# A change to a kernel

A Trainium2 kernel in raw Bass. Each change is traced through the code before it is run; then its result is given, and at the end why.

## The inputs

From the reference program:

~~~python
kernel_name = 'mk_dlrm_tower_d1_rec_r8_7016a3'
~~~

The reference program's inputs, by name, type and shape:

~~~text
dense_ctx: float32 [1024, 16]
ids: int32 [1024, 39]
tbl_0: float32 [1250, 16]
tbl_1: float32 [1000, 16]
tbl_2: float32 [12500, 16]
tbl_3: float32 [1250, 16]
tbl_4: float32 [125000, 16]
tbl_5: float32 [12500, 16]
tbl_6: float32 [1250, 16]
tbl_7: float32 [1250, 16]
tbl_8: float32 [1250, 16]
tbl_9: float32 [1250, 16]
tbl_10: float32 [1000, 16]
tbl_11: float32 [1250, 16]
tbl_12: float32 [1000, 16]
tbl_13: float32 [125000, 16]
tbl_14: float32 [1000, 16]
tbl_15: float32 [125000, 16]
tbl_16: float32 [1250, 16]
tbl_17: float32 [1250, 16]
tbl_18: float32 [12500, 16]
tbl_19: float32 [125000, 16]
tbl_20: float32 [12500, 16]
tbl_21: float32 [12500, 16]
tbl_22: float32 [1250, 16]
tbl_23: float32 [1000, 16]
tbl_24: float32 [1250, 16]
tbl_25: float32 [1000, 16]
tbl_26: float32 [1250, 16]
tbl_27: float32 [125000, 16]
tbl_28: float32 [12500, 16]
tbl_29: float32 [1000, 16]
tbl_30: float32 [1000, 16]
tbl_31: float32 [1000, 16]
tbl_32: float32 [12500, 16]
tbl_33: float32 [1250, 16]
tbl_34: float32 [1250, 16]
tbl_35: float32 [125000, 16]
tbl_36: float32 [125000, 16]
tbl_37: float32 [1250, 16]
tbl_38: float32 [1000, 16]
W_top1: float32 [272, 512]
b_top1: float32 [512]
W_top2: float32 [512, 256]
b_top2: float32 [256]
W_top3: float32 [256, 1]
L0_rec_w0: float32 [39, 39, 128]
L0_rec_w1: float32 [39, 64, 128]
L0_rec_w2: float32 [39, 64, 128]
L0_rec_b0: float32 [128]
L0_rec_b1: float32 [128]
L0_rec_b2: float32 [128]
~~~

## The kernel

This version passes the check below.

~~~python
from contextlib import ExitStack
import concourse.bass as bass
from concourse import mybir
F32 = mybir.dt.float32
F32R = mybir.dt.float32r
I32 = mybir.dt.int32
ALU = mybir.AluOpType
ACT = mybir.ActivationFunctionType
AX_X = mybir.AxisListType.X
P = 128
FIELDS = 39
DIM = 16
BATCH = 1024
SIZE = 128
HALF = SIZE // 2
TILE = 512
SAMPLES = TILE // DIM
TILES = BATCH // SAMPLES
GROUPS = P // FIELDS
GP = GROUPS * FIELDS
SLOTS = -(-SAMPLES // GROUPS)
LAST_SLOTS = SAMPLES - (GROUPS - 1) * SLOTS
ROTATIONS = FIELDS // 2 + 1
C0 = -(-ROTATIONS // GROUPS)
C0_ROWS = [FIELDS * min(GROUPS, ROTATIONS - GROUPS * c) for c in range(C0)]
C1 = -(-FIELDS // 2)
C1_ROWS = [P] * C1
UNIT = 4
NATIVE, OWN, POOL, STACKED = range(4)
UNITS = {
    "0a": (OWN, 0, 3), "0b": (NATIVE, 3, C0),
    "1a": (NATIVE, 12, 16), "1b": (POOL, 0, 4), "1c": (OWN, 8, 12), "1d": (POOL, 4, 8),
    "1e": (NATIVE, 16, C1 - 1), "1s": (STACKED, C1 - 1, C1),
    "2a": (NATIVE, 12, 16), "2b": (POOL, 0, 4), "2c": (NATIVE, 8, 12), "2d": (POOL, 4, 8),
    "2e": (NATIVE, 16, C1 - 1), "2s": (STACKED, C1 - 1, C1),
}
SPLIT = [3, 12, 8]
SPREAD = {u[1]: UNITS[u][1:] for u in ("1a", "1b", "1c", "1d")}
SPREAD["e"] = (16, C1)
START, END = "start", "end"
FORMED = (["0a", "0b", "1a", "1b", "1c", "1d", "1e"],
          ["0a", "0b", "2a", "2b", "2c", "2d", "1a", "1b", "2e", "1c", "1d", "1e"],
          ["2a", "2b", "2c", "2d", "2e"])
HIGHS = (["0a", "1b", "1c", "1d", "1s"],
         ["0a", "2b", "2d", "1b", "2s", "1c", "1d", "1s"],
         ["2b", "2d", "2s"])
OWN_LOWS = (["0a", "1c", "1s"],
            ["0a", "2s", "1c", "1s"],
            ["2s"])
POOL_LOWS = (["1b", "1d"],
             ["2b", "2d", "1b", "1d"],
             ["2b", "2d"])
TAKEN = (["0b", "0a", "1a", "1b", "1c", "1e", "1d", "1s"],
         ["0b", "0a", "2a", "2c", "2b", "1a", "2d", "2e", "2s", "1b", "1c", "1e", "1d", "1s"],
         ["2a", "2c", "2b", "2d", "2e", "2s"])
RING = 4
POOL_RING = 2
def count(steps, t, unit=None, kinds=range(4), ago=0):
    start, turn, end = steps
    def of_kinds(units):
        return sum(UNITS[u][0] in kinds for u in units)
    def upto(units):
        return of_kinds(units[:units.index(unit) + 1]) if unit else 0
    if t is START:
        return upto(start)
    if t is END:
        return of_kinds(start) + of_kinds(turn) * (TILES - 1 - ago) + upto(turn if ago else end)
    return of_kinds(start) + upto(turn) - of_kinds(turn) * ago + t * of_kinds(turn)
def slot(t, unit):
    return (count(FORMED, t if t is START or t is END else 0, unit) - 1) % RING
assert len(FORMED[1]) % RING == 0
assert [UNITS[u][0] for u in FORMED[0][1 - RING:]] == [UNITS[u][0] for u in FORMED[1][1 - RING:]]
H1 = 512
H2 = 256
CTX = 16
M1 = H1 // P
M2 = H2 // P
BANK = 512
NH = BATCH // BANK
def tower(nc, table, ids, offsets, ctx_t, w0a, w0b, w1, w2, b0, b1, b2, wt1, bt1, wt2, bt2, wt3, out):
    with ExitStack() as ctx:
        def sb(name, shape, dt=F32):
            return ctx.enter_context(nc.sbuf_tensor(name, shape, dt))
        def sem(name):
            return ctx.enter_context(nc.semaphore(name))
        x0_dram = nc.dram_tensor("x0_rows", [TILES, 2 * FIELDS, TILE], F32, kind="Internal").ap()
        ids_sb = sb("ids_sb", [GP, TILES * SLOTS], I32)
        offsets_sb = sb("offsets_sb", [GP, SLOTS], I32)
        rows_sb = sb("rows_sb", [GP, SLOTS], I32)
        gathered = sb("gathered", [GP, SLOTS * DIM])
        leaving = sb("leaving", [GP, SLOTS * DIM])
        x0_rep = sb("x0_rep", [GP, TILE])
        x0_rot = sb("x0_rot", [GP, C0, TILE])
        x0_spread = sb("x0_spread", [P, C1, TILE])
        prod = sb("prod", [P, RING, UNIT, TILE])
        own_hi = sb("own_hi", [P, UNIT, TILE], F32R)
        own_lo = sb("own_lo", [P, UNIT, TILE], F32R)
        pool_hi = sb("pool_hi", [P, POOL_RING, UNIT, TILE], F32R)
        pool_lo = sb("pool_lo", [P, POOL_RING, UNIT, TILE], F32R)
        stacked = sb("stacked", [P, TILE], F32R)
        direct01 = sb("direct01", [P, TILE])
        direct2 = sb("direct2", [P, TILE])
        w0_sb = sb("w0_sb", [GP, C0, SIZE])
        w1_sb = sb("w1_sb", [P, C1 - 1 - SPLIT[1], SIZE])
        w2_sb = sb("w2_sb", [P, C1 - 1 - SPLIT[2], SIZE])
        w0_hi = sb("w0_hi", [GP, SPLIT[0], SIZE], F32R)
        w0_lo = sb("w0_lo", [GP, SPLIT[0], SIZE], F32R)
        w1_hi = sb("w1_hi", [P, SPLIT[1], SIZE], F32R)
        w1_lo = sb("w1_lo", [P, SPLIT[1], SIZE], F32R)
        w2_hi = sb("w2_hi", [P, SPLIT[2], SIZE], F32R)
        w2_lo = sb("w2_lo", [P, SPLIT[2], SIZE], F32R)
        ws_hi = sb("ws_hi", [P, 2, SIZE], F32R)
        ws_lo = sb("ws_lo", [HALF, 2, SIZE], F32R)
        b0_sb = sb("b0_sb", [P, 1])
        b1_sb = sb("b1_sb", [P, 1])
        b2_sb = sb("b2_sb", [P, 1])
        z = sb("z", [P, 2, BATCH])
        ctx_sb = sb("ctx_sb", [CTX, BATCH])
        wt1_sb = sb("wt1_sb", [P, 2, H1])
        wt1c_sb = sb("wt1c_sb", [CTX, H1])
        wt2_sb = sb("wt2_sb", [P, M1, H2])
        wt3_sb = sb("wt3_sb", [P, M2])
        bt1_sb = sb("bt1_sb", [P, M1])
        bt2_sb = sb("bt2_sb", [P, M2])
        def staged(slot, rows, chunks):
            return prod[0:rows, slot, :, :].rearrange("p u n -> p (u n)")[:, 0:chunks * SIZE].rearrange(
                "p (c s) -> p c s", s=SIZE)
        w1_staged, w2_staged, w0b_staged = staged(0, P, SPLIT[1]), staged(1, P, SPLIT[2]), staged(2, GP, C0)
        ws_staged = staged(3, P, 2)
        spread_flat = x0_spread[:, :, :].rearrange("p c n -> p (c n)")
        h1 = spread_flat[:, 0:M1 * BATCH].rearrange("p (m n) -> p m n", m=M1)
        h2 = spread_flat[:, M1 * BATCH:(M1 + M2) * BATCH].rearrange("p (m n) -> p m n", m=M2)
        y = spread_flat[0:1, (M1 + M2) * BATCH:(M1 + M2 + 1) * BATCH]
        ps = ctx.enter_context(nc.psum_tensor("ps", [P, 8, BANK], F32))
        ps0, ps1, ps2 = (ps[:, i, :] for i in range(3))
        rep_ps = ps[0:GP, 3, :]
        x1 = ps[:, 4, :]
        x2 = ps[:, 5, :]
        ids_loaded = sem("ids_loaded")
        rows_ready = sem("rows_ready")
        rows_seen = sem("rows_seen")
        tile_gathered = sem("tile_gathered")
        leaving_ready = sem("leaving_ready")
        x0_written = sem("x0_written")
        rep_loaded = sem("rep_loaded")
        rep_ready = sem("rep_ready")
        rot_loaded = sem("rot_loaded")
        spread_loaded = {letter: sem("spread_loaded_" + letter) for letter in SPREAD}
        w0_loaded = sem("w0_loaded")
        w0b_loaded = sem("w0b_loaded")
        w0b_zeroed = sem("w0b_zeroed")
        w0_ready = sem("w0_ready")
        w1_loaded = sem("w1_loaded")
        w2_loaded = sem("w2_loaded")
        ws_loaded = sem("ws_loaded")
        whi_ready = sem("whi_ready")
        wlo_ready = sem("wlo_ready")
        biases_loaded = sem("biases_loaded")
        top_loaded = sem("top_loaded")
        prod_ready = sem("prod_ready")
        hi_ready = sem("hi_ready")
        own_lo_ready = sem("own_lo_ready")
        pool_lo_ready = sem("pool_lo_ready")
        used = {NATIVE: sem("native_used"), OWN: sem("own_used"), POOL: sem("pool_used"),
                STACKED: sem("stacked_used")}
        x1_ready = sem("x1_ready")
        x2_ready = sem("x2_ready")
        direct0_ready = sem("direct0_ready")
        direct1_ready = sem("direct1_ready")
        direct2_ready = sem("direct2_ready")
        sum01_done = sem("sum01_done")
        sum2_done = sem("sum2_done")
        h1_done = sem("h1_done")
        h1_ready = sem("h1_ready")
        h2_done = sem("h2_done")
        h2_ready = sem("h2_ready")
        y_done = sem("y_done")
        y_ready = sem("y_ready")
        out_written = sem("out_written")
        def x0_rows(t, first, pattern):
            return bass.AP(tensor=x0_dram.tensor, offset=t * (2 * FIELDS * TILE) + first, ap=pattern)
        block = ctx.enter_context(nc.Block())
        @block.gpsimd
        def _(pool):
            def low_parts(t, unit):
                _, first, end = UNITS[unit]
                i = POOL_LOWS[0 if t is START else 1].index(unit) % POOL_RING
                pool.wait_ge(hi_ready, count(HIGHS, t, unit))
                nc.gpsimd.tensor_tensor(pool_lo[:, i, 0:end - first, :], prod[:, slot(t, unit), 0:end - first, :],
                                        pool_hi[:, i, 0:end - first, :].bitcast(F32), ALU.subtract
                                        ).then_inc(pool_lo_ready, 1)
            def look_up(t):
                nc.gpsimd.tensor_tensor(rows_sb[:], ids_sb[:, bass.ds(t * SLOTS, SLOTS)], offsets_sb[:],
                                        ALU.add).then_inc(rows_ready, 1)
                pool.wait_ge(rows_ready, t + 1)
                pool.sem_inc(rows_seen, 1)
            def gather(first, end):
                for j in range(first, end):
                    nc.gpsimd.indirect_dma_start(
                        gathered[:, DIM * j:DIM * (j + 1)], None, table[:, :],
                        bass.IndirectOffsetOnAxis(ap=rows_sb[:, j:j + 1], axis=0),
                    ).then_inc(tile_gathered, 16)
            pool.wait_ge(ids_loaded, 32)
            look_up(0)
            gather(0, SLOTS)
            pool.wait_ge(leaving_ready, 1)
            look_up(1)
            gather(0, SLOTS)
            low_parts(START, "1b")
            pool.wait_ge(leaving_ready, 2)
            look_up(2)
            gather(0, 2)
            low_parts(START, "1d")
            gather(2, SLOTS)
            with pool.Fori(0, TILES - 3) as t:
                low_parts(t, "2b")
                pool.wait_ge(leaving_ready, t + 3)
                look_up(t + 3)
                gather(0, 1)
                low_parts(t, "2d")
                low_parts(t, "1b")
                gather(1, 3)
                low_parts(t, "1d")
                gather(3, SLOTS)
            with pool.Fori(TILES - 3, TILES - 1) as t:
                for unit in POOL_LOWS[1]:
                    low_parts(t, unit)
            for unit in POOL_LOWS[2]:
                low_parts(END, unit)
        @block.sync
        def _(sp):
            def group(g):
                return slice(FIELDS * g, FIELDS * (g + 1)), -(-(ROTATIONS - g) // GROUPS)
            sp.dma_start(ids_sb[:], ids).then_inc(ids_loaded, 16)
            sp.dma_start(offsets_sb[:], offsets).then_inc(ids_loaded, 16)
            for g in range(GROUPS):
                rows, n = group(g)
                sp.dma_start(w0_sb[rows, 0:n, :], w0a[g::GROUPS].rearrange("c i s -> i c s")).then_inc(w0_loaded, 16)
            sp.wait_ge(w0b_zeroed, 1)
            for g in range(GROUPS):
                rows, n = group(g)
                first = 1 if g == 0 else 0
                sp.dma_start(w0b_staged[rows, first:n, :],
                             w0b[g + GROUPS * first::GROUPS].rearrange("c i s -> i c s")).then_inc(w0b_loaded, 16)
            for i, w, w_staged, w_sb, loaded in ((1, w1, w1_staged, w1_sb, w1_loaded),
                                                 (2, w2, w2_staged, w2_sb, w2_loaded)):
                whole = w[0:(C1 - 1) * P, :].rearrange("(c p) s -> p c s", p=P)
                sp.dma_start(w_staged, whole[:, 0:SPLIT[i], :]).then_inc(loaded, 16)
                sp.dma_start(w_sb[:, :, :], whole[:, SPLIT[i]:, :]).then_inc(loaded, 16)
                for g in range(2):
                    sp.dma_start(ws_staged[HALF * g:HALF * (g + 1), i - 1, :], w[(C1 - 1) * P:, :]).then_inc(ws_loaded, 16)
            for b, b_sb in ((b0, b0_sb), (b1, b1_sb), (b2, b2_sb)):
                sp.dma_start(b_sb[:], b.rearrange("(s a) -> s a", a=1)).then_inc(biases_loaded, 16)
            def write_x0(tile):
                sp.wait_ge(leaving_ready, tile + 1)
                for r in reversed(range(GROUPS)):
                    n = DIM * (SLOTS if r < GROUPS - 1 else LAST_SLOTS)
                    sp.dma_start(x0_rows(tile, r * SLOTS * DIM, [[TILE, FIELDS], [FIELDS * TILE, 2], [1, n]]),
                                 leaving[FIELDS * r:FIELDS * (r + 1), 0:n].unsqueeze(1).to_broadcast([FIELDS, 2, n])
                                 ).then_inc(x0_written, 16)
            def load_rotations(t):
                for g in range(GROUPS):
                    rows, _ = group(g)
                    sp.dma_start(x0_rep[rows, :], x0_rows(t, 0, [[TILE, FIELDS], [1, TILE]])).then_inc(rep_loaded, 16)
                for g in range(GROUPS):
                    rows, n = group(g)
                    sp.dma_start(x0_rot[rows, 0:n, :],
                                 x0_rows(t, g * TILE, [[TILE, FIELDS], [GROUPS * TILE, n], [1, TILE]])
                                 ).then_inc(rot_loaded, 16)
            def load_spread(t, letter):
                c, end = SPREAD[letter]
                for g in (1, 0):
                    n = min(end, (FIELDS - g + 1) // 2) - c
                    sp.dma_start(x0_spread[HALF * g:HALF * (g + 1), c:c + n, :],
                                 x0_rows(t, (2 * c + g) * TILE, [[0, HALF], [2 * TILE, n], [1, TILE]])
                                 ).then_inc(spread_loaded[letter], 16)
                if end == C1:
                    sp.dma_start(x0_spread[HALF:P, end - 1, :], x0_rows(t, (FIELDS - 1) * TILE, [[0, HALF], [1, TILE]])
                                 ).then_inc(spread_loaded[letter], 16)
            def reload_spread(t, letter):
                sp.wait_ge(prod_ready, count(FORMED, t, "2" + letter))
                load_spread(t + 1, letter)
            def reload_rotations(t, turn, ahead):
                sp.wait_ge(prod_ready, count(FORMED, turn, "0b"))
                sp.wait_ge(x0_written, 16 * GROUPS * t + 16 * GROUPS * (ahead + 1))
                load_rotations(t + ahead)
            write_x0(0)
            sp.wait_ge(x0_written, 16 * GROUPS)
            load_rotations(0)
            for letter in SPREAD:
                load_spread(0, letter)
            write_x0(1)
            for dst, src in ((ctx_sb[:], ctx_t),
                             (wt1_sb[:], wt1[0:2 * P, :].rearrange("(c p) n -> p c n", p=P)),
                             (wt1c_sb[:], wt1[2 * P:, :]),
                             (wt2_sb[:], wt2.rearrange("(c p) n -> p c n", p=P)),
                             (wt3_sb[:], wt3), (bt1_sb[:], bt1), (bt2_sb[:], bt2)):
                sp.dma_start(dst, src).then_inc(top_loaded, 16)
            reload_rotations(0, START, 1)
            def reload(t):
                for letter in "abcd":
                    reload_spread(t, letter)
                write_x0(t + 2)
                reload_spread(t, "e")
                reload_rotations(t, t, 2)
            with sp.Fori(0, TILES - 2) as t:
                reload(t)
            for letter in SPREAD:
                reload_spread(TILES - 2, letter)
            sp.wait_ge(y_ready, NH)
            sp.dma_start(out.rearrange("b a -> a b"), y).then_inc(out_written, 16)
            sp.wait_ge(out_written, 16)
        @block.vector
        def _(dve):
            dve.sem_inc(sum01_done, 1)
            dve.sem_inc(sum2_done, 1)
            nc.vector.memset(w0b_staged[:, 0, :], 0.0).then_inc(w0b_zeroed, 1)
            dve.wait_ge(w0_loaded, 16 * GROUPS)
            dve.wait_ge(w0b_loaded, 16 * GROUPS)
            nc.vector.tensor_tensor(w0_sb[:, 0:C0 - 1, :], w0_sb[:, 0:C0 - 1, :], w0b_staged[:, 0:C0 - 1, :],
                                    ALU.add).then_inc(w0_ready, 1)
            rows = C0_ROWS[C0 - 1]
            nc.vector.tensor_tensor(w0_sb[0:rows, C0 - 1, :], w0_sb[0:rows, C0 - 1, :], w0b_staged[0:rows, C0 - 1, :],
                                    ALU.add).then_inc(w0_ready, 1)
            for i, (w, w_hi, w_lo) in enumerate(((w0_sb[:, 0:SPLIT[0], :], w0_hi, w0_lo),
                                                 (w1_staged, w1_hi, w1_lo), (w2_staged, w2_hi, w2_lo),
                                                 (ws_staged[0:HALF], ws_hi[0:HALF], ws_lo))):
                dve.wait_ge(whi_ready, i + 1)
                nc.vector.tensor_tensor(w_lo[:], w, w_hi[:].bitcast(F32), ALU.subtract).then_inc(wlo_ready, 1)
            dve.wait_ge(wlo_ready, 4)
            def products(t, unit, chunk_rows, left, right):
                units = FORMED[0] if t is START else FORMED[1] + FORMED[2 if t is END else 1]
                place = len(units) - 1 - units[::-1].index(unit) - RING
                if place >= 0:
                    holder = units[place]
                    ago = int(t is not START and place < len(FORMED[1]))
                    if UNITS[holder][0] == NATIVE:
                        dve.wait_ge(used[NATIVE], count(TAKEN, t, holder, [NATIVE], ago))
                    elif UNITS[holder][0] == OWN:
                        dve.wait_ge(own_lo_ready, count(OWN_LOWS, t, holder, ago=ago))
                    else:
                        dve.wait_ge(pool_lo_ready, count(POOL_LOWS, t, holder, ago=ago))
                    if holder[1] == "e":
                        dve.wait_ge(own_lo_ready, count(OWN_LOWS, t, holder[0] + "s", ago=ago))
                _, first, end = UNITS[unit]
                end += unit[1] == "e"
                full = sum(chunk_rows[c] == chunk_rows[0] for c in range(first, end))
                for c, m in ((first, full), (first + full, end - first - full)):
                    if m:
                        rows = chunk_rows[c]
                        last = nc.vector.tensor_tensor(prod[0:rows, slot(t, unit), c - first:c - first + m, :],
                                                       left(rows, c, m), right(rows, c, m), ALU.mult)
                last.then_inc(prod_ready, 1)
            def low_parts(t, unit, rows=P):
                _, first, end = UNITS[unit]
                dve.wait_ge(hi_ready, count(HIGHS, t, unit))
                nc.vector.tensor_tensor(own_lo[0:rows, 0:end - first, :], prod[0:rows, slot(t, unit), 0:end - first, :],
                                        own_hi[0:rows, 0:end - first, :].bitcast(F32), ALU.subtract
                                        ).then_inc(own_lo_ready, 1)
            def stacked_low_parts(t, unit):
                dve.wait_ge(hi_ready, count(HIGHS, t, unit))
                nc.vector.tensor_tensor(stacked[HALF:P, :], prod[HALF:P, slot(t, unit[0] + "e"), UNIT - 1, :],
                                        stacked[HALF:P, :].bitcast(F32), ALU.subtract).then_inc(own_lo_ready, 1)
            def same(x):
                return lambda rows, c, m: x[0:rows, :].unsqueeze(1).to_broadcast([rows, m, TILE])
            def chunks_of(x):
                return lambda rows, c, m: x[0:rows, c:c + m, :]
            def layer0(t, tile):
                dve.wait_ge(rep_ready, tile + 1)
                dve.wait_ge(rot_loaded, 16 * GROUPS * (tile + 1))
                for unit in ("0a", "0b"):
                    products(t, unit, C0_ROWS, chunks_of(x0_rot), same(rep_ps))
                low_parts(t, "0a", GP)
            def form(t, tile, unit, x):
                if x is x1:
                    letter = unit[1]
                    dve.wait_ge(spread_loaded[letter], (48 if letter == "e" else 32) * (tile + 1))
                products(t, unit, C1_ROWS, chunks_of(x0_spread), same(x))
            def sum_dims(z_out, src):
                return nc.vector.tensor_reduce(z_out, src.rearrange("p (b d) -> p b d", d=DIM), AX_X, ALU.add)
            def sum01(t):
                dve.wait_ge(direct0_ready, t + 1)
                dve.wait_ge(direct1_ready, t + 1)
                sum_dims(z[:, 0, bass.ds(t * SAMPLES, SAMPLES)], direct01[:, :]).then_inc(sum01_done, 1)
            def sum2(t):
                dve.wait_ge(direct2_ready, t + 2)
                sum_dims(z[:, 1, bass.ds(t * SAMPLES, SAMPLES)], direct2[:, :]).then_inc(sum2_done, 1)
            layer0(START, 0)
            dve.wait_ge(x1_ready, 2)
            for unit in ("1a", "1b", "1c", "1d"):
                form(START, 0, unit, x1)
            low_parts(START, "1c")
            form(START, 0, "1e", x1)
            stacked_low_parts(START, "1s")
            dve.wait_ge(pool_lo_ready, 1)
            with dve.Fori(0, TILES - 1) as t:
                layer0(t, t + 1)
                dve.wait_ge(x2_ready, 2 * (t + 1))
                for unit in ("2a", "2b", "2c", "2d"):
                    form(t, t, unit, x2)
                sum01(t)
                dve.wait_ge(x1_ready, 2 * (t + 2))
                form(t, t + 1, "1a", x1)
                form(t, t + 1, "1b", x1)
                form(t, t, "2e", x2)
                form(t, t + 1, "1c", x1)
                stacked_low_parts(t, "2s")
                form(t, t + 1, "1d", x1)
                low_parts(t, "1c")
                form(t, t + 1, "1e", x1)
                sum2(t)
                stacked_low_parts(t, "1s")
            last = TILES - 1
            dve.wait_ge(x2_ready, 2 * TILES)
            for unit in ("2a", "2b", "2c", "2d", "2e"):
                form(END, last, unit, x2)
            stacked_low_parts(END, "2s")
            sum01(last)
            sum2(last)
            for n in range(NH):
                dve.wait_ge(y_done, n + 1)
                nc.vector.tensor_copy(y[:, BANK * n:BANK * (n + 1)], ps[0:1, n, :]).then_inc(y_ready, 1)
        @block.tensor
        def _(pe):
            LAYERS = ((C0_ROWS, w0_sb, 0, w0_hi, w0_lo, ps0),
                      (C1_ROWS, w1_sb, SPLIT[1], w1_hi, w1_lo, ps1),
                      (C1_ROWS, w2_sb, SPLIT[2], w2_hi, w2_lo, ps2))
            def contract(t, unit):
                layer = int(unit[0])
                chunk_rows, w_native, native_first, w_hi, w_lo, out_ps = LAYERS[layer]
                of_layer = [u for u in TAKEN[0 if t is START else 2 if t is END else 1] if u[0] == unit[0]]
                start, stop = unit == of_layer[0], unit == of_layer[-1]
                kind, first, end = UNITS[unit]
                if kind == NATIVE:
                    pe.wait_ge(prod_ready, count(FORMED, t, unit))
                elif kind == POOL:
                    pe.wait_ge(pool_lo_ready, count(POOL_LOWS, t, unit))
                else:
                    pe.wait_ge(own_lo_ready, count(OWN_LOWS, t, unit))
                if kind == STACKED:
                    nc.tensor.matmul(out_ps, ws_hi[:, layer - 1, :], stacked[:, :], start=start, stop=False)
                    mm = nc.tensor.matmul(out_ps, ws_lo[:, layer - 1, :], stacked[0:HALF, :], start=False, stop=stop)
                    mm.then_inc(used[STACKED], 1)
                    return
                i = (count(POOL_LOWS, t if t is START or t is END else 0, unit) - 1) % POOL_RING if kind == POOL else 0
                for c in range(first, end):
                    rows = slice(0, chunk_rows[c])
                    begin, finish = start and c == first, stop and c == end - 1
                    if kind == NATIVE:
                        mm = nc.tensor.matmul(out_ps, w_native[rows, c - native_first, :],
                                              prod[rows, slot(t, unit), c - first, :], start=begin, stop=finish)
                    else:
                        hi, lo = ((own_hi[rows, c - first, :], own_lo[rows, c - first, :]) if kind == OWN else
                                  (pool_hi[rows, i, c - first, :], pool_lo[rows, i, c - first, :]))
                        nc.tensor.matmul(out_ps, w_hi[rows, c, :], lo, start=begin, stop=False)
                        nc.tensor.matmul(out_ps, w_lo[rows, c, :], hi, start=False, stop=False)
                        mm = nc.tensor.matmul(out_ps, w_hi[rows, c, :], hi, start=False, stop=finish)
                mm.then_inc(used[kind], 1)
            pe.wait_ge(w0_ready, 2)
            pe.wait_ge(wlo_ready, 4)
            pe.wait_ge(w1_loaded, 32)
            pe.wait_ge(w2_loaded, 32)
            for unit in TAKEN[0]:
                contract(START, unit)
            with pe.Fori(0, TILES - 1) as t:
                for unit in TAKEN[1]:
                    if unit == "0b":
                        pe.wait_ge(direct0_ready, t + 1)
                    elif unit == "2a":
                        pe.wait_ge(direct2_ready, t + 1)
                    elif unit == "1a":
                        pe.wait_ge(direct1_ready, t + 1)
                    contract(t, unit)
            pe.wait_ge(direct2_ready, TILES)
            for unit in TAKEN[2]:
                contract(END, unit)
            pe.wait_ge(top_loaded, 16 * 7)
            pe.wait_ge(direct2_ready, TILES + 1)
            pe.wait_ge(sum01_done, TILES + 1)
            pe.wait_ge(sum2_done, TILES + 1)
            for n in range(NH):
                cols = slice(BANK * n, BANK * (n + 1))
                for m in range(M1):
                    outs = slice(P * m, P * (m + 1))
                    nc.tensor.matmul(ps[:, M1 * n + m, :], wt1_sb[:, 0, outs], z[:, 0, cols], start=True, stop=False)
                    nc.tensor.matmul(ps[:, M1 * n + m, :], wt1_sb[:, 1, outs], z[:, 1, cols], start=False, stop=False)
                    nc.tensor.matmul(ps[:, M1 * n + m, :], wt1c_sb[:, outs], ctx_sb[:, cols],
                                     start=False, stop=True).then_inc(h1_done, 1)
            for n in range(NH):
                for m in range(M2):
                    pe.wait_ge(h1_ready, M1 * (n + 1))
                    for c in range(M1):
                        mm = nc.tensor.matmul(ps[:, M1 * n + m, :], wt2_sb[:, c, P * m:P * (m + 1)],
                                              h1[:, c, BANK * n:BANK * (n + 1)], start=(c == 0), stop=(c == M1 - 1))
                    mm.then_inc(h2_done, 1)
            for n in range(NH):
                pe.wait_ge(h2_ready, M2 * (n + 1))
                for c in range(M2):
                    mm = nc.tensor.matmul(ps[0:1, n, :], wt3_sb[:, c:c + 1], h2[:, c, BANK * n:BANK * (n + 1)],
                                          start=(c == 0), stop=(c == M2 - 1))
                mm.then_inc(y_done, 1)
        @block.scalar
        def _(act):
            def relu(dst, src, bias):
                return nc.scalar.activation(dst, src, ACT.Relu, bias=bias)
            def copy(dst, src):
                return nc.scalar.activation(dst, src, ACT.Copy)
            LOW, HIGH = slice(0, HALF), slice(HALF, SIZE)
            def high_parts(t, unit, rows=P):
                kind, first, end = UNITS[unit]
                formed = unit[0] + "e" if kind == STACKED else unit
                act.wait_ge(prod_ready, count(FORMED, t, formed))
                ring = POOL_RING if kind == POOL else 1
                n = count(TAKEN, t if t is START or t is END else 0, unit, [kind])
                if n > ring:
                    act.wait_ge(used[kind], count(TAKEN, t, unit, [kind]) - ring)
                if kind == STACKED:
                    dst, src = stacked[:, :], prod[:, slot(t, formed), UNIT - 1, :]
                else:
                    hi = own_hi if kind == OWN else pool_hi[:, (n - 1) % POOL_RING, :, :]
                    dst, src = hi[0:rows, 0:end - first, :], prod[0:rows, slot(t, unit), 0:end - first, :]
                copy(dst, src).then_inc(hi_ready, 1)
            def take_x0(tile, first=False):
                act.wait_ge(tile_gathered, 16 * SLOTS * (tile + 1))
                if not first:
                    act.wait_ge(x0_written, 16 * GROUPS * tile)
                copy(leaving[:], gathered[:]).then_inc(leaving_ready, 1)
            def copy_rep(tile):
                act.wait_ge(rep_loaded, 16 * GROUPS * (tile + 1))
                copy(rep_ps, x0_rep[:, :]).then_inc(rep_ready, 1)
            def next_factor(out_ps, bias, x, x_ready):
                for half in (LOW, HIGH):
                    relu(x[half, :], out_ps[LOW, :], bias[LOW, :]).then_inc(x_ready, 1)
            def direct_outputs(tile, out_ps, bias, direct, direct_ready):
                act.wait_ge(sum01_done, tile + 1)
                relu(direct, out_ps[HIGH, :], bias[HIGH, :]).then_inc(direct_ready, 1)
            def factor1(t):
                act.wait_ge(used[OWN], count(TAKEN, t, "0a", [OWN]))
                next_factor(ps0, b0_sb, x1, x1_ready)
            def direct0(tile):
                direct_outputs(tile, ps0, b0_sb, direct01[LOW, :], direct0_ready)
            def outputs1(t, tile):
                act.wait_ge(used[STACKED], count(TAKEN, t, None, [STACKED]))
                next_factor(ps1, b1_sb, x2, x2_ready)
                direct_outputs(tile, ps1, b1_sb, direct01[HIGH, :], direct1_ready)
            def outputs2(t, tile):
                act.wait_ge(used[STACKED], count(TAKEN, t, "2s", [STACKED]))
                act.wait_ge(sum2_done, tile + 1)
                relu(direct2[:, :], ps2, b2_sb[:, :]).then_inc(direct2_ready, 1)
            act.sem_inc(direct2_ready, 1)
            act.wait_ge(w0_ready, 1)
            copy(w0_hi[:], w0_sb[:, 0:SPLIT[0], :]).then_inc(whi_ready, 1)
            act.wait_ge(w1_loaded, 32)
            copy(w1_hi[:], w1_staged).then_inc(whi_ready, 1)
            act.wait_ge(w2_loaded, 32)
            copy(w2_hi[:], w2_staged).then_inc(whi_ready, 1)
            act.wait_ge(ws_loaded, 64)
            copy(ws_hi[:], ws_staged).then_inc(whi_ready, 1)
            act.wait_ge(biases_loaded, 16 * 3)
            take_x0(0, first=True)
            copy_rep(0)
            high_parts(START, "0a", GP)
            take_x0(1)
            factor1(START)
            direct0(0)
            for unit in ("1b", "1c", "1d", "1s"):
                high_parts(START, unit)
            def turn(t, writes):
                copy_rep(t + 1)
                high_parts(t, "0a", GP)
                outputs1(t, t)
                high_parts(t, "2b")
                if writes:
                    take_x0(t + 2)
                factor1(t)
                direct0(t + 1)
                high_parts(t, "2d")
                high_parts(t, "1b")
                high_parts(t, "2s")
                high_parts(t, "1c")
                high_parts(t, "1d")
                outputs2(t, t)
                high_parts(t, "1s")
            with act.Fori(0, TILES - 2) as t:
                turn(t, True)
            turn(TILES - 2, False)
            outputs1(END, TILES - 1)
            for unit in ("2b", "2d", "2s"):
                high_parts(END, unit)
            outputs2(END, TILES - 1)
            act.wait_ge(top_loaded, 16 * 7)
            for n in range(NH):
                for m in range(M1):
                    act.wait_ge(h1_done, M1 * n + m + 1)
                    relu(h1[:, m, BANK * n:BANK * (n + 1)], ps[:, M1 * n + m, :], bt1_sb[:, m:m + 1]).then_inc(h1_ready, 1)
            for n in range(NH):
                for m in range(M2):
                    act.wait_ge(h2_done, M2 * n + m + 1)
                    relu(h2[:, m, BANK * n:BANK * (n + 1)], ps[:, M1 * n + m, :], bt2_sb[:, m:m + 1]).then_inc(h2_ready, 1)
def kernel(**inputs):
    import numpy as np
    import concourse.bacc as bacc
    from concourse.bass_utils import run_bass_kernel_spmd
    a = {k: np.asarray(v) for k, v in inputs.items()}
    tables = [a[f"tbl_{f}"] for f in range(FIELDS)]
    starts = np.cumsum([0] + [t.shape[0] for t in tables[:-1]]).astype(np.int32)
    sample = np.minimum(np.arange(GROUPS)[:, None] * SLOTS + np.arange(SLOTS)[None, :], SAMPLES - 1)
    ids = a["ids"].reshape(TILES, SAMPLES, FIELDS)[:, sample, :]
    ids = ids.transpose(1, 3, 0, 2).reshape(GP, TILES * SLOTS)
    offsets = np.broadcast_to(np.tile(starts, GROUPS)[:, None], (GP, SLOTS))
    i = np.arange(FIELDS)[None, :]
    k = (i + np.arange(ROTATIONS)[:, None]) % FIELDS
    w0 = a["L0_rec_w0"]
    host = {
        "table": np.concatenate(tables, axis=0),
        "ids": ids, "offsets": offsets,
        "ctx_t": a["dense_ctx"].T,
        "w0a": w0[i, k], "w0b": w0[k, i],
        "w1": a["L0_rec_w1"].reshape(FIELDS * HALF, SIZE),
        "w2": a["L0_rec_w2"].reshape(FIELDS * HALF, SIZE),
        "b0": a["L0_rec_b0"], "b1": a["L0_rec_b1"], "b2": a["L0_rec_b2"],
        "wt1": a["W_top1"], "bt1": a["b_top1"].reshape(M1, P).T,
        "wt2": a["W_top2"], "bt2": a["b_top2"].reshape(M2, P).T,
        "wt3": a["W_top3"].reshape(M2, P).T,
    }
    host = {k_: np.ascontiguousarray(v) for k_, v in host.items()}
    nc = bacc.Bacc("TRN2", target_bir_lowering=False, num_devices=1)
    args = [nc.dram_tensor(k_, v.shape, mybir.dt.from_np(v.dtype), kind="ExternalInput").ap() for k_, v in host.items()]
    args.append(nc.dram_tensor("out", (BATCH, 1), F32, kind="ExternalOutput").ap())
    tower(nc, *args)
    result = run_bass_kernel_spmd(nc, [host], core_ids=[0])
    return result.results[0]["out"]
~~~

## The check

Each version is built for the chip and then run in the instruction-level simulator with its race detector on. The run must end, and the outputs must be finite and agree with the reference within bounds. A version can fail by a data race, a semaphore race, a deadlock, NaN or inf, wrong values, a read of memory that it has not written, or a refusal by the build. The simulator fills memory that was never written with NaN and refuses most reads of bytes that still belong to an earlier tile.

## Change 1, to the kernel above

~~~diff
--- before.py
+++ after.py
@@ -70,6 +70,7 @@
     return (count(FORMED, t if t is START or t is END else 0, unit) - 1) % RING
 assert len(FORMED[1]) % RING == 0
 assert [UNITS[u][0] for u in FORMED[0][1 - RING:]] == [UNITS[u][0] for u in FORMED[1][1 - RING:]]
+TOP_LOADS = 11
 H1 = 512
 H2 = 256
 CTX = 16
@@ -90,8 +91,6 @@
         gathered = sb("gathered", [GP, SLOTS * DIM])
         leaving = sb("leaving", [GP, SLOTS * DIM])
         x0_rep = sb("x0_rep", [GP, TILE])
-        x0_rot = sb("x0_rot", [GP, C0, TILE])
-        x0_spread = sb("x0_spread", [P, C1, TILE])
         prod = sb("prod", [P, RING, UNIT, TILE])
         own_hi = sb("own_hi", [P, UNIT, TILE], F32R)
         own_lo = sb("own_lo", [P, UNIT, TILE], F32R)
@@ -115,9 +114,9 @@
         b1_sb = sb("b1_sb", [P, 1])
         b2_sb = sb("b2_sb", [P, 1])
         z = sb("z", [P, 2, BATCH])
-        ctx_sb = sb("ctx_sb", [CTX, BATCH])
+        ctx_sb = sb("ctx_sb", [3 * CTX, BATCH])
         wt1_sb = sb("wt1_sb", [P, 2, H1])
-        wt1c_sb = sb("wt1c_sb", [CTX, H1])
+        wt1c_sb = sb("wt1c_sb", [3 * CTX, H1])
         wt2_sb = sb("wt2_sb", [P, M1, H2])
         wt3_sb = sb("wt3_sb", [P, M2])
         bt1_sb = sb("bt1_sb", [P, M1])
@@ -127,15 +126,37 @@
                 "p (c s) -> p c s", s=SIZE)
         w1_staged, w2_staged, w0b_staged = staged(0, P, SPLIT[1]), staged(1, P, SPLIT[2]), staged(2, GP, C0)
         ws_staged = staged(3, P, 2)
-        spread_flat = x0_spread[:, :, :].rearrange("p c n -> p (c n)")
-        h1 = spread_flat[:, 0:M1 * BATCH].rearrange("p (m n) -> p m n", m=M1)
-        h2 = spread_flat[:, M1 * BATCH:(M1 + M2) * BATCH].rearrange("p (m n) -> p m n", m=M2)
-        y = spread_flat[0:1, (M1 + M2) * BATCH:(M1 + M2 + 1) * BATCH]
+        with ExitStack() as passing:
+            x0_rot = passing.enter_context(
+                nc.sbuf_tensor("x0_rot", [GP, C0, TILE], F32))
+            x0_spread = passing.enter_context(
+                nc.sbuf_tensor("x0_spread", [P, C1, TILE], F32))
+        z_hi = sb("z_hi", [P, 2, BATCH], F32R)
+        ctx_parts = sb("ctx_parts", [3 * CTX, BATCH], F32R)
+        wt1c_parts = sb("wt1c_parts", [3 * CTX, H1], F32R)
+        h1_hi0 = sb("h1_hi0", [P, M1, BANK], F32R)
+        h1_hi1 = sb("h1_hi1", [P, M1, BANK], F32R)
+        h1_lo0 = sb("h1_lo0", [P, M1, BANK], F32R)
+        h1 = sb("h1", [P, M1, BANK])
+        h1_lo1 = sb("h1_lo1", [P, M1, BANK], F32R)
+        h1_hi, h1_lo = (h1_hi0, h1_hi1), (h1_lo0, h1_lo1)
+        own_hi_flat = own_hi[:, :, :].rearrange("p u n -> p (u n)")
+        wt1_hi = own_hi_flat[:, 0:2 * H1].rearrange("p (c n) -> p c n", c=2)
+        wt1_lo = own_hi_flat[:, 2 * H1:4 * H1].rearrange("p (c n) -> p c n", c=2)
+        z_lo = own_lo[:, :, :].rearrange("p u n -> p (u n)").rearrange("p (c n) -> p c n", c=2)
+        wt2_hi, wt2_lo = (x[:, 0, :, :].rearrange("p u n -> p (u n)")[:, 0:M1 * H2].rearrange(
+            "p (c n) -> p c n", c=M1) for x in (pool_hi, pool_lo))
+        wt1c_hi = x0_rep[0:3 * CTX, :].bitcast(F32R)
+        h2 = prod[:, 1, :, :].rearrange("p (m h) n -> p m h n", h=NH)
+        y = prod[0:1, 0, 0:NH, :]
         ps = ctx.enter_context(nc.psum_tensor("ps", [P, 8, BANK], F32))
         ps0, ps1, ps2 = (ps[:, i, :] for i in range(3))
         rep_ps = ps[0:GP, 3, :]
         x1 = ps[:, 4, :]
         x2 = ps[:, 5, :]
+        BANKS1 = ((6, 7, 3, 4), (0, 1, 5, 2))
+        BANKS2 = ((6, 7), (3, 4))
+        BANKS3 = (6, 3)
         ids_loaded = sem("ids_loaded")
         rows_ready = sem("rows_ready")
         rows_seen = sem("rows_seen")
@@ -170,8 +191,13 @@
         direct2_ready = sem("direct2_ready")
         sum01_done = sem("sum01_done")
         sum2_done = sem("sum2_done")
+        z_hi_ready = sem("z_hi_ready")
+        z_lo_ready = sem("z_lo_ready")
+        top_hi_ready = sem("top_hi_ready")
+        top_lo_ready = sem("top_lo_ready")
         h1_done = sem("h1_done")
-        h1_ready = sem("h1_ready")
+        h1_hi_ready = sem("h1_hi_ready")
+        h1_lo_ready = sem("h1_lo_ready")
         h2_done = sem("h2_done")
         h2_ready = sem("h2_ready")
         y_done = sem("y_done")
@@ -290,9 +316,10 @@
             for letter in SPREAD:
                 load_spread(0, letter)
             write_x0(1)
-            for dst, src in ((ctx_sb[:], ctx_t),
-                             (wt1_sb[:], wt1[0:2 * P, :].rearrange("(c p) n -> p c n", p=P)),
-                             (wt1c_sb[:], wt1[2 * P:, :]),
+            for i in range(3):
+                sp.dma_start(ctx_sb[CTX * i:CTX * (i + 1)], ctx_t).then_inc(top_loaded, 16)
+                sp.dma_start(wt1c_sb[CTX * i:CTX * (i + 1)], wt1[2 * P:, :]).then_inc(top_loaded, 16)
+            for dst, src in ((wt1_sb[:], wt1[0:2 * P, :].rearrange("(c p) n -> p c n", p=P)),
                              (wt2_sb[:], wt2.rearrange("(c p) n -> p c n", p=P)),
                              (wt3_sb[:], wt3), (bt1_sb[:], bt1), (bt2_sb[:], bt2)):
                 sp.dma_start(dst, src).then_inc(top_loaded, 16)
@@ -308,7 +335,7 @@
             for letter in SPREAD:
                 reload_spread(TILES - 2, letter)
             sp.wait_ge(y_ready, NH)
-            sp.dma_start(out.rearrange("b a -> a b"), y).then_inc(out_written, 16)
+            sp.dma_start(out.rearrange("(h b) a -> a h b", h=NH), y).then_inc(out_written, 16)
             sp.wait_ge(out_written, 16)
         @block.vector
         def _(dve):
@@ -411,15 +438,38 @@
                 sum2(t)
                 stacked_low_parts(t, "1s")
             last = TILES - 1
+            def low(dst, src, hi):
+                return nc.vector.tensor_tensor(dst, src, hi.bitcast(F32), ALU.subtract)
+            done = slice(0, BATCH - SAMPLES)
+            dve.wait_ge(z_hi_ready, 1)
+            low(z_lo[:, :, done], z[:, :, done], z_hi[:, :, done]).then_inc(z_lo_ready, 1)
+            lo_rows = slice(2 * CTX, 3 * CTX)
+            for i, (dst, src, hi) in enumerate((
+                    (wt1_lo, wt1_sb[:], wt1_hi),
+                    (ctx_parts[lo_rows, :], ctx_sb[lo_rows, :], ctx_parts[lo_rows, :]),
+                    (wt1c_parts[0:2 * CTX, :], wt1c_sb[0:2 * CTX, :], wt1c_hi[0:2 * CTX, :]))):
+                dve.wait_ge(top_hi_ready, i + 1)
+                low(dst, src, hi).then_inc(top_lo_ready, 1)
             dve.wait_ge(x2_ready, 2 * TILES)
             for unit in ("2a", "2b", "2c", "2d", "2e"):
                 form(END, last, unit, x2)
             stacked_low_parts(END, "2s")
             sum01(last)
+            def h1_low_parts(n):
+                for m in range(M1):
+                    dve.wait_ge(h1_hi_ready, 2 * (M1 * n + m + 1))
+                    low(h1_lo[n][:, m, :], h1[:, m, :], h1_hi[n][:, m, :]).then_inc(h1_lo_ready, 1)
+            h1_low_parts(0)
+            dve.wait_ge(top_hi_ready, 6)
+            low(wt2_lo, wt2_sb[:], wt2_hi).then_inc(top_lo_ready, 1)
             sum2(last)
+            late = slice(BATCH - SAMPLES, BATCH)
+            dve.wait_ge(z_hi_ready, 2)
+            low(z_lo[:, :, late], z[:, :, late], z_hi[:, :, late]).then_inc(z_lo_ready, 1)
+            h1_low_parts(1)
             for n in range(NH):
                 dve.wait_ge(y_done, n + 1)
-                nc.vector.tensor_copy(y[:, BANK * n:BANK * (n + 1)], ps[0:1, n, :]).then_inc(y_ready, 1)
+                nc.vector.tensor_copy(y[:, n, :], ps[0:1, BANKS3[n], :]).then_inc(y_ready, 1)
         @block.tensor
         def _(pe):
             LAYERS = ((C0_ROWS, w0_sb, 0, w0_hi, w0_lo, ps0),
@@ -471,34 +521,48 @@
                     elif unit == "1a":
                         pe.wait_ge(direct1_ready, t + 1)
                     contract(t, unit)
+            def mlp1(n):
+                cols = slice(BANK * n, BANK * (n + 1))
+                for m in range(M1):
+                    outs = slice(P * m, P * (m + 1))
+                    bank = ps[:, BANKS1[n][m], :]
+                    for c in range(2):
+                        nc.tensor.matmul(bank, wt1_hi[:, c, outs], z_lo[:, c, cols], start=(c == 0), stop=False)
+                        nc.tensor.matmul(bank, wt1_lo[:, c, outs], z_hi[:, c, cols], start=False, stop=False)
+                        nc.tensor.matmul(bank, wt1_hi[:, c, outs], z_hi[:, c, cols], start=False, stop=False)
+                    nc.tensor.matmul(bank, wt1c_parts[:, outs], ctx_parts[:, cols],
+                                     start=False, stop=True).then_inc(h1_done, 1)
+            def mlp2(n):
+                for m in range(M2):
+                    outs = slice(P * m, P * (m + 1))
+                    bank = ps[:, BANKS2[n][m], :]
+                    for c in range(M1):
+                        pe.wait_ge(h1_lo_ready, M1 * n + (M1 if n == 0 else c + 1))
+                        nc.tensor.matmul(bank, wt2_hi[:, c, outs], h1_lo[n][:, c, :], start=(c == 0), stop=False)
+                        nc.tensor.matmul(bank, wt2_lo[:, c, outs], h1_hi[n][:, c, :], start=False, stop=False)
+                        mm = nc.tensor.matmul(bank, wt2_hi[:, c, outs], h1_hi[n][:, c, :],
+                                              start=False, stop=(c == M1 - 1))
+                    mm.then_inc(h2_done, 1)
+            def mlp3(n):
+                for c in range(M2):
+                    pe.wait_ge(h2_ready, M2 * n + M2)
+                    mm = nc.tensor.matmul(ps[0:1, BANKS3[n], :], wt3_sb[:, c:c + 1], h2[:, c, n, :],
+                                          start=(c == 0), stop=(c == M2 - 1))
+                mm.then_inc(y_done, 1)
+            pe.wait_ge(z_lo_ready, 1)
+            pe.wait_ge(top_lo_ready, 3)
+            pe.wait_ge(top_hi_ready, 5)
+            mlp1(0)
             pe.wait_ge(direct2_ready, TILES)
             for unit in TAKEN[2]:
                 contract(END, unit)
-            pe.wait_ge(top_loaded, 16 * 7)
-            pe.wait_ge(direct2_ready, TILES + 1)
-            pe.wait_ge(sum01_done, TILES + 1)
-            pe.wait_ge(sum2_done, TILES + 1)
-            for n in range(NH):
-                cols = slice(BANK * n, BANK * (n + 1))
-                for m in range(M1):
-                    outs = slice(P * m, P * (m + 1))
-                    nc.tensor.matmul(ps[:, M1 * n + m, :], wt1_sb[:, 0, outs], z[:, 0, cols], start=True, stop=False)
-                    nc.tensor.matmul(ps[:, M1 * n + m, :], wt1_sb[:, 1, outs], z[:, 1, cols], start=False, stop=False)
-                    nc.tensor.matmul(ps[:, M1 * n + m, :], wt1c_sb[:, outs], ctx_sb[:, cols],
-                                     start=False, stop=True).then_inc(h1_done, 1)
-            for n in range(NH):
-                for m in range(M2):
-                    pe.wait_ge(h1_ready, M1 * (n + 1))
-                    for c in range(M1):
-                        mm = nc.tensor.matmul(ps[:, M1 * n + m, :], wt2_sb[:, c, P * m:P * (m + 1)],
-                                              h1[:, c, BANK * n:BANK * (n + 1)], start=(c == 0), stop=(c == M1 - 1))
-                    mm.then_inc(h2_done, 1)
-            for n in range(NH):
-                pe.wait_ge(h2_ready, M2 * (n + 1))
-                for c in range(M2):
-                    mm = nc.tensor.matmul(ps[0:1, n, :], wt3_sb[:, c:c + 1], h2[:, c, BANK * n:BANK * (n + 1)],
-                                          start=(c == 0), stop=(c == M2 - 1))
-                mm.then_inc(y_done, 1)
+            pe.wait_ge(top_lo_ready, 4)
+            mlp2(0)
+            pe.wait_ge(z_lo_ready, 2)
+            mlp1(1)
+            mlp3(0)
+            mlp2(1)
+            mlp3(1)
         @block.scalar
         def _(act):
             def relu(dst, src, bias):
@@ -584,19 +648,47 @@
             with act.Fori(0, TILES - 2) as t:
                 turn(t, True)
             turn(TILES - 2, False)
-            outputs1(END, TILES - 1)
-            for unit in ("2b", "2d", "2s"):
-                high_parts(END, unit)
-            outputs2(END, TILES - 1)
-            act.wait_ge(top_loaded, 16 * 7)
-            for n in range(NH):
-                for m in range(M1):
-                    act.wait_ge(h1_done, M1 * n + m + 1)
-                    relu(h1[:, m, BANK * n:BANK * (n + 1)], ps[:, M1 * n + m, :], bt1_sb[:, m:m + 1]).then_inc(h1_ready, 1)
-            for n in range(NH):
+            done = slice(0, BATCH - SAMPLES)
+            act.wait_ge(sum01_done, TILES)
+            act.wait_ge(sum2_done, TILES)
+            copy(z_hi[:, :, done], z[:, :, done]).then_inc(z_hi_ready, 1)
+            act.wait_ge(top_loaded, 16 * TOP_LOADS)
+            act.wait_ge(used[OWN], count(TAKEN, END, None, [OWN]))
+            copy(wt1_hi, wt1_sb[:]).then_inc(top_hi_ready, 1)
+            copy(ctx_parts[:, :], ctx_sb[:]).then_inc(top_hi_ready, 1)
+            copy(wt1c_hi, wt1c_sb[:]).then_inc(top_hi_ready, 1)
+            act.wait_ge(top_lo_ready, 3)
+            for rows in (slice(0, CTX), slice(2 * CTX, 3 * CTX)):
+                copy(wt1c_parts[rows, :], wt1c_hi[rows, :].bitcast(F32)).then_inc(top_hi_ready, 1)
+            def h1_outputs(n, m):
+                act.wait_ge(h1_done, M1 * n + m + 1)
+                if n:
+                    act.wait_ge(h1_lo_ready, M1)
+                for dst in (h1, h1_hi[n]):
+                    relu(dst[:, m, :], ps[:, BANKS1[n][m], :], bt1_sb[:, m:m + 1]).then_inc(h1_hi_ready, 1)
+            def h2_outputs(n):
                 for m in range(M2):
                     act.wait_ge(h2_done, M2 * n + m + 1)
-                    relu(h2[:, m, BANK * n:BANK * (n + 1)], ps[:, M1 * n + m, :], bt2_sb[:, m:m + 1]).then_inc(h2_ready, 1)
+                    relu(h2[:, m, n, :], ps[:, BANKS2[n][m], :], bt2_sb[:, m:m + 1]).then_inc(h2_ready, 1)
+            outputs1(END, TILES - 1)
+            high_parts(END, "2b")
+            h1_outputs(0, 0)
+            h1_outputs(0, 1)
+            high_parts(END, "2d")
+            h1_outputs(0, 2)
+            high_parts(END, "2s")
+            h1_outputs(0, 3)
+            act.wait_ge(used[POOL], count(TAKEN, END, "2b", [POOL]))
+            copy(wt2_hi, wt2_sb[:]).then_inc(top_hi_ready, 1)
+            outputs2(END, TILES - 1)
+            late = slice(BATCH - SAMPLES, BATCH)
+            act.wait_ge(sum01_done, TILES + 1)
+            act.wait_ge(sum2_done, TILES + 1)
+            copy(z_hi[:, :, late], z[:, :, late]).then_inc(z_hi_ready, 1)
+            h2_outputs(0)
+            for m in range(M1):
+                h1_outputs(1, m)
+            h2_outputs(1)
 def kernel(**inputs):
     import numpy as np
     import concourse.bacc as bacc
~~~

### Trace

1. The diff, hunk by hunk.
- `TOP_LOADS = 11` is new.
- `x0_rot` and `x0_spread` move into an inner `ExitStack` that closes. `z_hi`, `ctx_parts`, `wt1c_parts`, `h1_hi0`, `h1_hi1`, `h1_lo0`, `h1`, `h1_lo1` are allocated after it.
- `ctx_sb` and `wt1c_sb` grow to 48 rows.
- Views: `wt1_hi/lo` over `own_hi`, `z_lo` over `own_lo`, `wt2_hi/lo` over `pool_hi/lo` slot 0, `wt1c_hi` over `x0_rep`, `h2`/`y` over `prod` slots 1/0. Bank lists BANKS1..3.
- Semaphores: `z_hi_ready`, `z_lo_ready`, `top_hi_ready`, `top_lo_ready`, `h1_hi_ready`, `h1_lo_ready`.
- Sync: three copies of the context loads and a new output pattern.
- Vector: low parts before and after the END units. Tensor: `mlp1/2/3`. Scalar: high parts and interleaved outputs.

2. Space and aliasing. `x0_rot` is 7*2048 = 14336 bytes and `x0_spread` 20*2048 = 40960. The new buffers are 8192+4096+2048 = 14336, then five of 8192 = 40960. If the closed stack gives its bytes back in order, growth is zero. `z_hi`, `ctx_parts` and `wt1c_parts` then lie on `x0_rot`; `h1_hi0` on spread chunks 0-3, `h1_hi1` on 4-7, `h1_lo0` on 8-11, `h1` on 12-15, `h1_lo1` on 16-19.

3. Is `x0_rot` still read when `z_hi` is written? TILES = 32. Its last reader is `layer0` for tile 31, in trip t=30. Scalar waits `sum2_done >= 32`; with the initial 1 and one per trip 0..30, that is `sum2(30)`, later in the Vector queue than `layer0`. The last rotation load is tile 31 (t=29, ahead 2), which Vector waited for. Closed.

4. Is a spread chunk still read when `h1` parts land on it? END forms 2a (12-15), 2b (0-3), 2c (8-11), 2d (4-7), 2e (16-19). `high_parts(END, "2b")` waits for the 2b product, so 2a is finished too. `h1_outputs(0, 0)` follows and touches `h1` (12-15) and `h1_hi0` (0-3). `h1_lo0` and `h1_lo1` are written by Vector after its own 2c and 2e, which its `hi_ready` wait for "2s" covers, since Scalar's `high_parts(END, "2s")` waits for the 2e product. `h1_hi1` is written only after `h1_lo_ready >= 4`, later than 2d. The last DMA into spread is tile 31, waited by `form(t, t + 1, ...)`. Closed.

5. Loads and counts. The loop issues 3*2 = 6 loads and the tuple 5, so 11 = `TOP_LOADS`. `top_hi_ready` goes 1,2,3 for wt1, ctx, wt1c, then 5 after the two row copies, then 6 for wt2. `top_lo_ready` goes 3, then 4. The waits 3, 5, 6, 4 match. `h1_hi_ready` rises by 2 per m, against `2 * (M1 * n + m + 1)`.

6. Context rows. `ctx_parts` ends as hi, hi, lo; `wt1c_parts` as hi, lo, hi (Scalar overwrites rows 0-15 after `top_lo_ready >= 3`). The row sum is hi*hi + lo*hi + hi*lo, as wanted. Row starts are 0 and 32. `wt1c_hi` on `x0_rep` follows `copy_rep(31)`, whose `rep_ready` Vector waited for ahead of the `sum2(30)` that Scalar waits for. Closed.

7. `own_hi` as wt1 storage. The guard is `act.wait_ge(used[OWN], count(TAKEN, END, None, [OWN]))`, which is 2 + 2*31 + 0 = 64: every 0a and 1c, the one of t=30 included. `wt1_lo` on Vector follows `top_hi_ready >= 1`, behind that guard. Closed.

8. `own_lo` as `z_lo` storage. The first write is `low(z_lo[:, :, done], ...)` behind `dve.wait_ge(z_hi_ready, 1)`. The last previous reader of `own_lo` is Tensor's `contract(30, "1c")`, chunks 8..11, all four units of 512 columns. `z_lo` done covers elements 0-991 and 1024-2015, so the bytes overlap. What orders the reader before the writer?
- Scalar increments `z_hi_ready` before it reaches the `used[OWN]` wait. Its waits just ahead are `sum01_done >= 32` and `sum2_done >= 32`.
- `sum2(30)` needs `direct2_ready >= 32`, from `outputs2(30)`, which waits for STACKED "2s". TAKEN[1] is 0b 0a 2a 2c 2b 1a 2d 2e 2s 1b 1c 1e 1d 1s, so 2s comes before 1c.
- Scalar in turn 30: "1c" waits `used[OWN]` minus 1, that is 0a(30). "1b" and "1d" wait for POOL 2b and 2d. "1s" waits for 2s.
- Vector in trip 30: 1c's ring holder is 2d (`pool_lo_ready`), 1d's is 1a (NATIVE), 1e's is 1b (`pool_lo_ready`). Pool's low part of 1b waits only on `hi_ready`.

9. Does a wait reach past 2s by another path? The latest Tensor event that Vector can know at the `z_lo` write is `used[STACKED]` of 2s(30). The matmuls of 1b and 1c come after it. In the loop the reuse of `own_lo` was safe because `low_parts` waits on `hi_ready`, and `high_parts` waited on `used[OWN]` of the previous holder. The new write takes `z_hi_ready` instead, which carries no such wait. The Trainium skill's overview says that the engines run independently unless a semaphore stands between them. The write and the read are unordered, so the suspicion holds.

10. PSUM. `mlp1(0)` uses 6, 7, 3, 4. Banks 3 and 4 were last read by Vector in trip 30, before `z_lo_ready`. `mlp1(1)` uses 0, 1, 5, 2 after `z_lo_ready >= 2`, behind `sum2(31)` and so `outputs2`. `mlp2(0)` reuses 6 and 7 after `h1_lo_ready >= 4`, which needs all eight relus. `mlp2(1)` reuses 3 and 4 likewise. `mlp3(0)` reuses 6 after `h2_ready >= 2`. Closed.

11. Remaining views. END 2b is POOL unit 127, slot 0; `wt2_hi` waits for its use, and Tensor's use of it also frees `pool_lo` slot 0. END prod slots are 2a 3, 2b 0, 2c 1, 2d 2, 2e 3. `h2` in slot 1 and `y` in slot 0 come after those uses.

12. Deadlock. Tensor's `mlp1(0)` needs Vector's first low parts and Scalar's copies, which need only trip 30, its OWN uses and the `top_loaded` loads, issued before the loop. `wt2_hi` waits for 2b, which follows `mlp1(0)` on Tensor; `h1_outputs(0, 3)` comes ahead of that wait and needs only `mlp1(0)`. No cycle appears.

13. Weighing. The only fault found is `z_lo` over `own_lo`: Vector's write and Tensor's operand reads in `contract(30, "1c")` have no ordering chain, whatever the usual timing. It stands in the semaphore graph of every run. If the reads usually finish first, values would stay right, but the race detector is on. The forecast is a data race.

Verdict before the run: it fails with a data race (chance of passing: 8 in 100).

### Result

The version failed with a data race.

~~~text
RaceCondition: Single-core race (core 0)
WRITE(own_lo) without proper synchronization with prior op READ(own_lo) which is PE instruction #2975, but this WRITE is only synchronized with PE instructions through #2962.
Prior Instruction I-870 :  PE Matmult wait:S[own_lo_ready]>=R[PE_tmp_867] out=[dt.float32@ps_set+512:[[4096, 128], [1, 512]]] in=[dt.float32r@own_lo_set:[[2048, 128], [1, 512]], dt.float32r@w1_hi_set+1024:[[1536, 128], [1, 128]]] start_tensor_calc=False stop_tensor_calc=False tile_size=(128, 128) tile_position=(0, 0) 
Current Instruction I-638 : DVE TensorTensor wait:S[z_hi_ready]>=1 out=[dt.float32r@own_lo_set:[[2048, 128], [1024, 2], [1, 992]]] in=[dt.float32@z_set:[[2048, 128], [1024, 2], [1, 992]], dt.float32@z_hi_set:[[2048, 128], [1024, 2], [1, 992]]] op=AluOpType.subtract  update:S[z_lo_ready]++1
~~~

## Trying a fix

Steps 8, 9 and 13 found this fault: PE #2975, reading `own_lo` with `w1_hi`, is `contract(30, "1c")`. The DVE write waits only for `z_hi_ready >= 1` and is ordered through PE #2962. Vector must itself wait for `used[OWN]` to reach 2 + 2*31 = 64.

~~~diff
--- before.py
+++ after.py
@@ -443,4 +443,5 @@
             done = slice(0, BATCH - SAMPLES)
             dve.wait_ge(z_hi_ready, 1)
+            dve.wait_ge(used[OWN], count(TAKEN, END, None, [OWN]))
             low(z_lo[:, :, done], z[:, :, done], z_hi[:, :, done]).then_inc(z_lo_ready, 1)
             lo_rows = slice(2 * CTX, 3 * CTX)
~~~

The count of 64 is reached only when the last 1c matmul completes, so every earlier `own_lo` read precedes `z_lo`. It is also the semaphore's final value. Vector has already formed everything Tensor needs to reach it, so no cycle appears. The later `z_lo` write inherits the order. The main risk is a second race among the many aliased buffers, or a value error that the first report hid; the walk through them finds none. Chance of passing: 85 in 100.

The patched version passed the check.

The pass confirms that the missing order was the fault and that no second one was hidden from the check; the patched version was not run on a chip. "Vector must itself wait" is false: Scalar could take its `used[OWN]` wait before the `z_hi` copy. This is a cure. It gives up only the overlap of the first `z_lo` subtraction with Tensor's "1b" and "1c" matmuls of the last trip.

## Why change 1 failed

The rule comes from the message (a write must be synchronized with the prior read) and from the Trainium skill's overview, which calls unsynchronized access by independent engines a real hazard. Before the change no write of `own_lo` followed its last read, since the END units hold no OWN unit. A chip could overwrite operands still to be read and corrupt the last tile's sums; not run.

The trace in hindsight. Steps 8 and 9 decided it, and both hold: Tensor is known only through "2s" of the last trip, while "1c" still reads `own_lo`. The 12 matmuls of "1b" between them fit the message's gap of 13 instructions.

Step 2 rested on a guess, "If the closed stack gives its bytes back in order"; the printed code does not show the allocator. The patched version settles that the build accepts the layout. It also settles, for the checker only, the doubts on `x0_rot`, the spread chunks, the PSUM banks and a deadlock, since it differs from the failing version only in the added wait. The failing run stopped at the race and showed nothing about the later lines.

To carry over. When a new tail buffer is a view of a loop's operand buffer, follow the writer's semaphore chain back to the last reader of those bytes in the final trip. A wait on that reader placed after the increment that releases the writer orders nothing for it.
